# A change to a kernel

A Trainium2 kernel in raw Bass. Each change is traced through the code before it is run; then its result is given, and at the end why.

## The inputs

From the reference program:

~~~python
kernel_name = 'mk_vit_tower_postln_d1_tok_img256_r4_55465c'
~~~

The reference program's inputs, by name, type and shape:

~~~text
x: float32 [4, 1, 1024, 64]
L0_tok_d_gamma_batched: float32 [1024, 1024]
L0_tok_Wq: float32 [64, 64]
L0_tok_bq: float32 [64]
L0_tok_Wk: float32 [64, 64]
L0_tok_bk: float32 [64]
L0_tok_Wv: float32 [64, 64]
L0_tok_bv: float32 [64]
L0_tok_Wo: float32 [64, 64]
L0_tok_bo: float32 [64]
L0_tok_prelu_a: float32 []
L0_attn_W_in: float32 [64, 256]
L0_attn_b_in: float32 [256]
L0_attn_W_conv: float32 [128, 128]
L0_attn_b_conv: float32 [128]
L0_attn_A_log: float32 [128, 16]
L0_attn_W_bc: float32 [128, 32]
L0_attn_b_bc: float32 [32]
L0_attn_W_dt: float32 [128, 128]
L0_attn_b_dt: float32 [128]
L0_attn_W_out: float32 [128, 64]
L0_attn_b_out: float32 [64]
L0_ffn_route_id: int32 [64]
L0_ffn_Wi: float32 [128, 64]
L0_ffn_bi: float32 [128]
L0_ffn_Wr: float32 [2, 16, 128, 128]
L0_ffn_br: float32 [2, 16, 128]
L0_ffn_Ws: float32 [2, 1, 128, 128]
L0_ffn_bs: float32 [2, 1, 128]
L0_ffn_Wo: float32 [64, 128]
L0_ffn_bo: float32 [64]
~~~

## The kernel

This version passes the check below. Parts that the changes do not touch are left out, as marked.

~~~python
from contextlib import ExitStack
import concourse.bass as bass
from concourse import mybir
F32 = mybir.dt.float32
BF16 = mybir.dt.bfloat16
I32 = mybir.dt.int32
ALU = mybir.AluOpType
ACT = mybir.ActivationFunctionType
AX = mybir.AxisListType
P = 128
IMAGES = 4
T = 1024
D = 64
INNER = 128
STATES = 16
HID = 128
EXPERTS = 16
LAYERS = 2
HALF = T // 2
TILES = T // P
GROUPS = 64
GROUPS_IMG = GROUPS // IMAGES
GROUP = T // GROUPS_IMG
STEPS = STATES
EPS = 1e-5
USE_Q, USE_S, USE_CONV, USE_GATE, USE_BC, USE_DT = 0, 2, 18, 20, 22, 24
WORK_USES = 26
SCORES = []
# ... lines 29 to 63 stand in the diff
for _name, _cols in PACK:
    PACK_AT[_name] = (PACK_COLS, _cols)
    PACK_COLS += _cols
PACK_FIRST = PACK_AT["ident"][0]
def vit_layer(nc, xT, gammaT, packed, routed_w, route, out):
    with ExitStack() as ctx:
        def sb(name, shape, dt=F32):
            return ctx.enter_context(nc.sbuf_tensor(name, shape, dt))
        def ps(name, shape):
            return ctx.enter_context(nc.psum_tensor(name, shape, F32))
        def sem(name):
            return ctx.enter_context(nc.semaphore(name))
        pack = sb("pack", [P, PACK_COLS])
        gam = sb("gam", [P, TILES, T])
        expert_w = sb("expert_w", [P, LAYERS, EXPERTS + 1, HID])
        group_w = sb("group_w", [P, GROUPS_IMG, LAYERS, HID])
        wvo = sb("wvo", [P, D])
        wqk = sb("wqk", [P, P])
# ... lines 82 to 100 stand in the diff
        gate = sb("gate", [P, 2, T])
        delta = sb("delta", [P, 2, T])
        u = sb("u", [P, 2, T])
        ub = sb("ub", [P, 3, T])
        h = sb("h", [P, 3, T])
        c_row = sb("c_row", [P, 4, T])
# ... lines 107 to 120 stand in the diff
        acc_r = ps("acc_r", [P, HALF])
        tail = ps("tail", [P, HALF])
        bc_dram = nc.dram_tensor("bc_dram", (IMAGES, 2 * STATES, T), F32, kind="Internal").ap()
        def const(name, rows=P, row0=0):
            at, cols = PACK_AT[name]
            return pack[row0:row0 + rows, at:at + cols]
        ident = const("ident")
# ... lines 128 to 130 left out
        s_gam = [sem(f"gamma_loaded_{j}") for j in range(TILES)]
        s_x = sem("x_loaded")
        s_route = sem("route_loaded")
        s_rw = sem("expert_weights_loaded")
        s_ones = sem("ones_row_set")
        s_wvo = sem("folded_weights_ready")
# ... lines 137 to 142 stand in the diff
        s_cw = sem("combined_weights_ready")
        s_gw = [sem(f"group_weights_loaded_{g}") for g in range(2)]
        work_full = sem("work_full")
        work_read = sem("work_read")
        tail_full = sem("tail_full")
        tail_read = sem("tail_read")
        side_full = sem("side_full")
        side_read = sem("side_read")
        v_full = sem("v_full")
        v_ready = sem("v_ready")
        gv_done = sem("mixed_used")
        prelu_part = sem("prelu_parts")
# ... lines 155 to 161 stand in the diff
        decay_ready = sem("decay_ready")
        ub_ready = sem("ub_ready")
        scan_done = sem("scan_done")
        c_loaded = [sem(f"c_row_loaded_{i}") for i in range(4)]
# ... lines 166 to 180 stand in the diff
            return [(b, m) for b, m in ((p - 2, n + STEPS), (p - 1, n)) if 0 <= b < IMAGES and m < LAST_STEPS]
        def step_of(p, n):
            head = p + 1 if p + 1 < IMAGES else None
            scan = p if 0 <= p < IMAGES else None
            return head, scan, last_steps(p, n), STEPS * p + n
        def work_use(image, use):
            return WORK_USES * image + use
        def tail_use(image, use):
            return TAIL_SETUP + TAIL_USES * image + use
# ... lines 190 to 199 stand in the diff
        def tail_taken(image, use):
            _, _, read, before = tail_at(image, use)
# ... lines 202 to 213 stand in the diff
            sp.dma_start(x_in[0:D, :], xT[0]).then_inc(s_x, 16)
            sp.dma_start(gam[:, 0, :], gammaT[0:P, :]).then_inc(s_gam[0], 16)
            for j in range(1, TILES):
                sp.dma_start(gam[:, j, :], gammaT[j * P:(j + 1) * P, :]).then_inc(s_gam[j], 16)
            sp.dma_start(expert_w[:, :, 0:EXPERTS, :], routed_w).then_inc(s_rw, 16)
            def load_c(k):
                b, n = k // STEPS, k % STEPS
                if k >= 4:
                    sp.wait_ge(hc_ready, k - 3)
                sp.dma_start(c_row[:, k % 4, :], bc_dram[b, STATES + n, :].partition_broadcast(P))\
                    .then_inc(c_loaded[k % 4], 16)
            def load_b(k):
                b, n = k // STEPS, k % STEPS
                if n == 0:
                    sp.wait_ge(bc_stored, 16 * (b + 1))
                if k >= 3:
                    sp.wait_ge(ub_ready, k - 2)
                sp.dma_start(b_row[:, k % 3, :], bc_dram[b, n, :].partition_broadcast(P)).then_inc(b_loaded[k % 3], 16)
# ... lines 232 to 238 left out
            for p in PHASES:
                for n in range(STEPS):
                    head, scan, last, k = step_of(p, n)
                    if head is not None and n == 11 and head + 1 < IMAGES:
                        sp.wait_ge(work_full, work_use(head, USE_CONV))
                        sp.dma_start(x_in[0:D, :], xT[head + 1]).then_inc(s_x, 16)
                    if head is not None and n == 14:
                        sp.wait_ge(work_read, work_use(head, USE_BC) + 2)
                        sp.dma_start(bc_dram[head], mixed[0:2 * STATES, 0, :]).then_inc(bc_stored, 16)
# ... lines 248 to 251 left out
                    for b, m in last:
                        if m < 8:
                            if b == 0 and m == 0:
                                sp.wait_ge(s_rt, 5)
# ... lines 256 to 263 stand in the diff
                                    .then_inc(stored, 16)
            sp.wait_ge(stored, 32 * IMAGES)
        @block.tensor
        def _(pe):
            def warm_up(bank, operand, times):
                for _ in range(times):
                    nc.tensor.matmul(bank[:, 0:2 * INNER], operand[:, 0:P], operand, start=True, stop=True)
# ... lines 271 to 276 left out
            nc.tensor.matmul(tail[:, 320:321], const("w_conv"), const("b_main"), start=True, stop=True)\
                .then_inc(tail_full, 1)
            def begin_work(image, use):
                if work_use(image, use) >= 2:
                    pe.wait_ge(work_read, work_use(image, use) - 1)
            def begin_tail(image, use):
                _, _, read, before = tail_at(image, use)
# ... lines 284 to 295 left out
            def states_out(k):
# ... lines 297 to 300 left out
                for c in range(TILES):
                    mm = nc.tensor.matmul(acc_y[:, c * P:(c + 1) * P], hc[:, k % 2, c * P:(c + 1) * P], ident,
                                          start=(n == 0 and c % 4 == 0), stop=(n == STATES - 1), is_transpose=True,
                                          skip_group_check=True)
                mm.then_inc(hc_used, 1)
# ... lines 306 to 309 left out
                    pe.wait_ge(s_wvo, 1)
                project(b, USE_Q, wqk[:, :], x_in)
            def values(b):
# ... lines 313 to 319 stand in the diff
                mm.then_inc(v_full, 1)
            def head_part(b, n):
                for unit in SCORES[n - 1] if n else ():
# ... lines 323 to 325 left out
                    pe.wait_ge(work_read, work_use(b, USE_S + unit) + 1)
                    if j == 0:
                        pe.wait_ge(v_ready, b + 1)
                    for i in range(2):
                        mm = nc.tensor.matmul(acc_r[D * i:D * i + D, :], v_sb[:, j, :],
                                              mixed[:, j % 2, i * HALF:(i + 1) * HALF],
                                              start=(j == 0), stop=(j == TILES - 1), skip_group_check=True)
                    mm.then_inc(gv_done, 1)
# ... lines 334 to 350 left out
            def conv_product(b):
                warm_up(work, gam[:, 0, 0:2 * INNER], 3)
                pe.wait_ge(h_ready, b + 1)
# ... lines 354 to 356 left out
            def head_late(b, n):
# ... lines 358 to 361 left out
                if n == 11:
                    pe.wait_ge(work_read, work_use(b, USE_CONV) + 2)
                    project(b, USE_BC, const("w_bc"), xc)
            def head_early(b, n):
                if n == 12:
                    project(b, USE_DT, const("w_dt"), xc)
            def last_part(b, n, half_step):
# ... lines 369 to 378 stand in the diff
                    i = use - USE_YT
                    pe.wait_ge(y_read, b + 1)
# ... lines 381 to 398 stand in the diff
                    layer, i = (use - USE_L1) // 2, (use - USE_L1) % 2
                    if layer == 0:
                        pe.wait_ge(s_gw[i], 16 * 8 * (b + 1))
                    for g in range(8 * i, 8 * i + 8):
# ... lines 403 to 414 stand in the diff
            for p in PHASES:
                for n in range(STEPS):
                    head, scan, last, k = step_of(p, n)
                    for b, m in last:
# ... lines 419 to 423 left out
                    if head is not None:
                        head_part(head, n)
                    for b, m in last:
                        last_part(b, m, LATE)
# ... lines 428 to 444 stand in the diff
            act.dma_start(pack[:, 0:PACK_FIRST], packed[:, 0:PACK_FIRST]).then_inc(s_pack, 16)
            act.dma_start(pack[:, PACK_FIRST:], packed[:, PACK_FIRST:]).then_inc(s_pack2, 16)
            act.preload_act_table_set("natural_log_exp_and_others")
# ... lines 448 to 453 stand in the diff
                    act.wait_ge(delta_ready, b + 1)
                    if b == 0:
                        act.wait_ge(s_na, 1)
                if k:
                    act.wait_ge(scan_done, k)
                nc.scalar.activation(decay[:, :], delta[:, b % 2, :], ACT.Exp, scale=neg_a[:, n:n + 1])\
                    .then_inc(decay_ready, 1)
            def halves(b, use, dst, func, **kw):
                for i in range(2):
                    act.wait_ge(work_full, work_use(b, use + i) + 1)
                    nc.scalar.activation(dst[:, i * HALF:(i + 1) * HALF], work[:, i * HALF:(i + 1) * HALF], func, **kw)\
                        .then_inc(work_read, 1)
            def gates(b):
                if b >= 2:
                    act.wait_ge(*tail_taken(b - 2, USE_YT + 1))
                halves(b, USE_GATE, gate[:, b % 2, :], ACT.Silu, bias=const("b_gate"))
                act.preload_act_table_set("natural_log_exp_and_others")
            def queries(b):
                halves(b, USE_Q, qT, ACT.Copy)
            def head_part(b, n):
                if n == 0:
# ... lines 475 to 520 stand in the diff
                    nc.scalar.activation(f[:, i * HALF:(i + 1) * HALF], bank[:, :], ACT.Relu, bias=const("b_i"))\
                        .then_inc(tail_taken(b, use)[0], 1)
                if use in (USE_L2, USE_L2 + 1):
                    layer, i = 1, use - USE_L2
                    act.wait_ge(*tail_filled(b, use))
                    for g in range(8 * i, 8 * i + 8):
                        op = nc.scalar.activation(f[:, g * GROUP:(g + 1) * GROUP],
                                                  bank[:, (g % 8) * GROUP:(g % 8 + 1) * GROUP], ACT.Relu,
                                                  bias=group_b[:, layer, GROUPS_IMG * b + g:GROUPS_IMG * b + g + 1])
                    op.then_inc(tail_taken(b, use)[0], 1)
            queries(0)
# ... lines 532 to 542 stand in the diff
                        last_part(b, m, EARLY)
                    if head is not None:
                        head_part(head, n)
# ... lines 546 to 552 left out
        def _(pool):
            def combine_weights():
                pool.wait_ge(s_pack2, 16)
                for layer in range(LAYERS):
                    at = PACK_AT["w_s"][0] + layer * HID
# ... lines 558 to 561 left out
                for layer in range(LAYERS):
                    w = expert_w[:, layer, 0:EXPERTS, :]
                    nc.gpsimd.tensor_tensor(w, w, expert_w[:, layer, EXPERTS, :].unsqueeze(1)
                                            .broadcast_to([P, EXPERTS, HID]), ALU.add).then_inc(s_cw, 1)
                pool.wait_ge(s_cw, 2)
                pool.sem_inc(s_cw, 1)
            def drive(k):
                b, n = k // STEPS, k % STEPS
                if n == 0:
                    pool.wait_ge(u_ready, b + 1)
# ... lines 572 to 576 left out
            def weigh(k):
                pool.wait_ge(scan_done, k + 1)
                pool.wait_ge(c_loaded[k % 4], 16 * (k // 4 + 1))
                if k >= 2:
# ... lines 581 to 602 stand in the diff
                        combine_weights()
        @block.vector
        def _(dve):
            nc.vector.memset(w_mc[:, :, :], 0.0).then_inc(s_mc0, 1)
            nc.vector.memset(x_in[D:P, :], 0.0).then_inc(s_ones, 1)
            dve.wait_ge(s_ones, 1)
            nc.vector.memset(x_in[D:D + 1, :], 1.0).then_inc(s_ones, 1)
            dve.wait_ge(tail_full, 1)
            dve.wait_ge(s_pack, 16)
            nc.vector.tensor_copy(wqk[:, :], tail[:, D:D + P]).then_inc(s_wvo, 1)
            nc.vector.tensor_copy(wvo[:, :], tail[:, 0:D]).then_inc(s_wvo, 1)
# ... lines 614 to 617 left out
            nc.vector.tensor_tensor(b_mc[:, :], tail[:, 320:321], const("b_conv"), ALU.add).then_inc(s_wvo, 1)
# ... lines 619 to 622 left out
            def routes():
# ... lines 624 to 627 left out
                nc.vector.tensor_scalar(onehot[:, :], route_f[:, :], const("expert", EXPERTS), None, ALU.is_equal)\
# ... lines 629 to 631 left out
                nc.vector.scalar_tensor_tensor(out=route_ok[:, 1, :], in0=route_f[0:1, :], scalar=float(EXPERTS - 1),
                                               in1=route_ok[:, 0, :], op0=ALU.is_le, op1=ALU.mult).then_inc(s_rt, 1)
# ... lines 634 to 638 left out
                nc.vector.tensor_scalar(route_x[:, :], route_ok[:, 0, :], float(EXPERTS), None, ALU.add)\
                    .then_inc(s_rt, 1)
            def group_bias():
# ... lines 642 to 650 stand in the diff
                if k >= 3:
                    dve.wait_ge(hc_ready, k - 2)
                nc.vector.tensor_tensor_scan(h[:, k % 3, :], decay[:, :], ub[:, k % 3, :], 0.0,
                                             ALU.mult, ALU.add).then_inc(scan_done, 1)
            def head_part(b, n):
                for unit in SCORES[n]:
                    j, i = unit // 2, unit % 2
                    at = slice(i * HALF, (i + 1) * HALF)
                    if b == 0:
                        dve.wait_ge(s_gam[j], 16)
                    dve.wait_ge(work_full, work_use(b, USE_S + unit) + 1)
                    if b and unit == 0:
                        dve.wait_ge(bc_stored, 16 * b)
                    if b and unit == 2:
                        dve.wait_ge(u_ready, b)
                    if TILES * b + j >= 2 and i == 0:
                        dve.wait_ge(gv_done, TILES * b + j - 1)
# ... lines 668 to 724 stand in the diff
                if use in (USE_YT, USE_YT + 1):
                    at = slice((use - USE_YT) * HALF, (use - USE_YT + 1) * HALF)
                    dve.wait_ge(*tail_filled(b, use))
# ... lines 728 to 741 stand in the diff
                    for g in range(8 * i, 8 * i + 8):
                        at = GROUPS_IMG * b + g
                        op = nc.vector.tensor_scalar(f[:, g * GROUP:(g + 1) * GROUP],
# ... lines 745 to 778 stand in the diff
                        head_part(head, n)
                    if scan is not None:
                        scan_step(k)
                    if head is None:
                        for b, m in last:
                            last_part(b, m, EARLY)
                    for b, m in last:
# ... lines 786 to 791 stand in the diff
                            .then_inc(u_ready, 1)
                    if p == -1 and n == 1:
                        routes()
                    if p == -1 and n == 13:
                        group_bias()
def kernel(**inputs):
# ... lines 798 to 802 left out
    att = {n[len("L0_attn_"):]: v for n, v in a.items() if n.startswith("L0_attn_")}
    ffn = {n[len("L0_ffn_"):]: v for n, v in a.items() if n.startswith("L0_ffn_")}
    packed = np.zeros((P, PACK_COLS), np.float32)
    def place(name, value, row0=0, col0=0):
        at = PACK_AT[name][0] + col0
        packed[row0:row0 + value.shape[0], at:at + value.shape[1]] = value
# ... lines 809 to 822 left out
    for i in range(4):
        place("w_bc", att["W_bc"], 0, 2 * STATES * i)
        place("b_bc", att["b_bc"][:, None], 2 * STATES * i)
# ... lines 826 to 838 stand in the diff
        place("w_s", ffn["Ws"][layer, 0].T, 0, HID * layer)
    place("expert", np.arange(EXPERTS, dtype=np.float32)[:, None])
# ... lines 841 to 854 left out
~~~

## The check

Each version is built for the chip and then run in the instruction-level simulator with its race detector on. The run must end, and the outputs must be finite and agree with the reference within bounds. A version can fail by a data race, a semaphore race, a deadlock, NaN or inf, wrong values, a read of memory that it has not written, or a refusal by the build. The simulator fills memory that was never written with NaN and refuses most reads of bytes that still belong to an earlier tile. The race detector takes semaphore waits and drains, with what follows from them, as order. Queue order serves between TensorE's matmuls and transposes, except in the row-tile case below; on another engine it does not order a compute instruction's write after an earlier compute instruction's read, whatever the distance. It also counts as data races, when nothing orders them, two engines on one PSUM bank and 32-partition quadrant, reads included; two matmuls from different row tiles of one tiling mode into one bank and quadrant; and two Pool instructions in which different Q7 cores both read or both write the same 16 partitions, the cores being counted from each operand's start partition. A wait on an engine's compute instruction covers its earlier compute instructions. Most reads of SBUF or PSUM bytes last written under another tensor's name are refused, padding included.

## Change 1, to the kernel above

~~~diff
--- before.py
+++ after.py
@@ -29,35 +29,32 @@
 for _count in (0, 2, 2, 2, 2, 2, 2, 2, 2, 0, 0, 0, 0, 0, 0, 0):
     _first = sum(len(x) for x in SCORES)
     SCORES.append(range(_first, _first + _count))
-USE_YT, USE_OUT1, USE_X1, USE_H1, USE_F0, USE_L1, USE_L2, USE_OUT2 = 0, 2, 3, 4, 5, 7, 9, 11
-TAIL_USES = 12
+USE_YT, USE_OUT1, USE_VAR1, USE_F0, USE_L1, USE_L2, USE_OUT2, USE_VAR2, USE_ROWS = 0, 2, 3, 4, 6, 8, 10, 11, 12
+TAIL_USES = 13
 TAIL_SETUP = 2
 EARLY, LATE = 0, 1
 TAIL_AT = {
-    (2, LATE): USE_YT, (3, LATE): USE_YT + 1, (4, LATE): USE_OUT1, (5, LATE): USE_X1, (9, LATE): USE_H1,
-    (11, LATE): USE_F0, (12, LATE): USE_F0 + 1, (13, LATE): USE_L1, (14, LATE): USE_L1 + 1,
-    (15, LATE): USE_L2, (16, LATE): USE_L2 + 1, (17, LATE): USE_OUT2,
+    (2, LATE): USE_YT, (3, LATE): USE_YT + 1, (4, LATE): USE_OUT1, (5, LATE): USE_VAR1,
+    (7, LATE): USE_F0, (8, LATE): USE_F0 + 1, (9, LATE): USE_L1, (10, LATE): USE_L1 + 1,
+    (11, LATE): USE_L2, (12, LATE): USE_L2 + 1, (13, LATE): USE_OUT2, (14, LATE): USE_VAR2, (16, LATE): USE_ROWS,
 }
 TAIL_FROM = {
-    USE_OUT1: (USE_YT, USE_YT + 1), USE_X1: (USE_OUT1,), USE_F0: (USE_H1,), USE_F0 + 1: (USE_H1,),
-    USE_L1: (USE_F0,), USE_L1 + 1: (USE_F0 + 1,), USE_L2: (USE_L1,), USE_L2 + 1: (USE_L1 + 1,),
-    USE_OUT2: (USE_L2,),
+    USE_OUT1: (USE_YT, USE_YT + 1), USE_L1: (USE_F0,), USE_L1 + 1: (USE_F0 + 1,), USE_L2: (USE_L1,),
+    USE_L2 + 1: (USE_L1 + 1,), USE_OUT2: (USE_L2, USE_L2 + 1),
 }
-LN_AT = (6, 18)
 ALONE = IMAGES - 2
 TAIL_AT_ALONE = {
-    (2, LATE): USE_YT, (3, LATE): USE_YT + 1, (4, LATE): USE_OUT1, (5, LATE): USE_X1, (9, LATE): USE_H1,
-    (10, LATE): USE_F0, (11, EARLY): USE_F0 + 1, (11, LATE): USE_L1, (12, LATE): USE_L1 + 1,
-    (13, LATE): USE_L2, (14, LATE): USE_L2 + 1, (15, LATE): USE_OUT2,
+    (2, LATE): USE_YT, (3, EARLY): USE_YT + 1, (4, LATE): USE_OUT1, (5, LATE): USE_VAR1,
+    (7, EARLY): USE_F0, (7, LATE): USE_F0 + 1, (8, LATE): USE_L1, (9, LATE): USE_L1 + 1,
+    (10, LATE): USE_L2, (11, LATE): USE_L2 + 1, (12, LATE): USE_OUT2, (13, LATE): USE_VAR2, (15, LATE): USE_ROWS,
 }
-LN_AT_ALONE = (6, 16)
-LAST_STEPS = LN_AT[1] + 4
+LAST_STEPS = 19
 PACK = [
     ("wqb", P), ("wkb", P), ("wvb", P), ("wo_tok", D), ("w_main_t", 2 * D), ("w_conv", INNER), ("b_main", 1),
-    ("b_conv", 1), ("bo_tok", 1), ("prelu_a", 1), ("a_log", STATES),
+    ("b_conv", 1), ("bo_tok", 1), ("prelu_a", 1), ("eps", 1), ("a_log", STATES),
     ("ident", P), ("w_gate", 2 * INNER), ("b_gate", 1), ("w_bc", 4 * 2 * STATES), ("b_bc", 1),
-    ("w_dt", INNER), ("b_dt", 1), ("w_out", D), ("b_out", 1), ("w_i", HID), ("b_i", 1),
-    ("w_o", D), ("b_o", D), ("b_r", LAYERS * HID), ("b_s", LAYERS), ("w_s", LAYERS * HID), ("expert", 1),
+    ("w_dt", INNER), ("b_dt", 1), ("w_out_t", INNER), ("b_out", 1), ("w_i", HID), ("b_i", 1),
+    ("w_o_t", HID), ("b_o", 1), ("centre", P), ("average", P), ("b_r", LAYERS * HID), ("b_s", LAYERS), ("w_s", LAYERS * HID), ("expert", 1),
 ]
 PACK_AT = {}
 PACK_COLS = 0
@@ -82,19 +79,20 @@
         w_mc = sb("w_mc", [P, 2, INNER])
         b_mc = sb("b_mc", [P, 1])
         neg_a = sb("neg_a", [P, STATES])
+        neg_ba = sb("neg_ba", [P, 2])
         route_i = sb("route_i", [EXPERTS, GROUPS], I32)
         route_f = sb("route_f", [EXPERTS, GROUPS])
         onehot = sb("onehot", [EXPERTS, GROUPS])
         route_ok = sb("route_ok", [1, 2, GROUPS])
         route_x = sb("route_x", [1, GROUPS], I32)
         group_b = sb("group_b", [P, LAYERS, GROUPS])
-        ln_s = sb("ln_s", [P, 5, TILES])
+        w_out_c = sb("w_out_c", [P, D])
+        w_o_c = sb("w_o_c", [P, D])
+        b_c = sb("b_c", [P, 2])
         x_in = sb("x_in", [P, T])
         qT = sb("qT", [P, T])
-        sp_pos = sb("sp_pos", [P, T])
         v_sb = sb("v_sb", [P, TILES, D])
         mixed = sb("mixed", [P, 2, T])
-        pre = sb("pre", [P, 2, HALF])
         hT = sb("hT", [P, 2, HALF])
         bc = mixed[:, 0, :]
         xc = mixed[:, 1, :]
@@ -107,14 +105,13 @@
         b_row = sb("b_row", [P, 3, T])
         hc = sb("hc", [P, 2, T])
         y_t = sb("y_t", [P, T])
-        h1T = y_t[:, 0:HALF]
         ln_x = sb("ln_x", [P, HALF])
         ln_q = sb("ln_q", [P, HALF])
-        h1 = sb("h1", [P, HALF])
-        h1b = sb("h1b", [P, HALF])
+        h1T = sb("h1T", [P, HALF])
+        ln_y = sb("ln_y", [P, HALF])
+        res = sb("res", [P, HALF])
         f = sb("f", [P, T])
         yg = f
-        res = ln_q
         acc_y = ps("acc_y", [P, T])
         decay = ps("decay", [P, T])
         work = ps("work", [P, T])
@@ -137,6 +134,7 @@
         s_mc0 = sem("conv_weights_zeroed")
         s_ea = sem("exp_a_ready")
         s_na = sem("neg_a_ready")
+        s_neg = sem("negative_bias_and_slope_ready")
         s_rt = sem("route_steps")
         s_ri = sem("route_or_none_ready")
         s_ws = sem("shared_weights_ready")
@@ -155,7 +153,6 @@
         h_ready = sem("h_ready")
         bc_stored = sem("bc_stored")
         sp_step = sem("softplus_steps")
-        sp_pos_ready = sem("softplus_positive_ready")
         delta_ready = sem("delta_ready")
         u_ready = sem("u_ready")
         b_loaded = [sem(f"b_row_loaded_{i}") for i in range(3)]
@@ -166,15 +163,10 @@
         hc_ready = sem("hc_ready")
         hc_used = sem("hc_used")
         y_read = sem("y_read")
-        ln_sum = sem("ln_sum")
-        ln_cent = sem("ln_centred")
         ln_sq = sem("ln_squared")
-        ln_var = sem("ln_variance")
-        ln_std = sem("ln_variance_eps")
         ln_log = sem("ln_log_steps")
-        ln_pow = sem("ln_scale_ready")
         ln_out = sem("ln_out")
-        h1b_ready = sem("h1_with_bias")
+        rows_ready = sem("rows_ready")
         stored = sem("out_stored")
         PHASES = range(-1, IMAGES + 2)
         def last_steps(p, n):
@@ -190,10 +182,9 @@
         def tail_at(image, use):
             if image < ALONE:
                 return tail[:, :], tail_full, tail_read, tail_use(image, use)
-            before = TAIL_USES // 2 * (image - ALONE) + use // 2
             if use % 2 == 0:
-                return tail[:, :], tail_full, tail_read, tail_use(ALONE, 0) + before
-            return work[:, 0:HALF], side_full, side_read, before
+                return tail[:, :], tail_full, tail_read, tail_use(ALONE, 0) + 7 * (image - ALONE) + use // 2
+            return work[:, 0:HALF], side_full, side_read, 6 * (image - ALONE) + use // 2
         def tail_filled(image, use):
             _, full, _, before = tail_at(image, use)
             return full, before + 1
@@ -202,12 +193,11 @@
             return read, before + 1
         def tail_to_fill(image, n, half_step):
             return (TAIL_AT if image < ALONE else TAIL_AT_ALONE).get((n, half_step))
-        def ln_at(image):
-            return LN_AT if image < ALONE else LN_AT_ALONE
         def tail_to_read(image, n, half_step):
             return tail_to_fill(image, n, EARLY) if half_step == LATE else tail_to_fill(image, n - 1, LATE)
-        def bcast(ap, shape):
-            return ap.unsqueeze(2).broadcast_to(shape)
+        def norm_to_apply(image, n, half_step):
+            use = tail_to_read(image, n, EARLY) if half_step == LATE else tail_to_read(image, n - 1, LATE)
+            return use if use in (USE_VAR1, USE_VAR2) else None
         block = ctx.enter_context(nc.Block())
         @block.sync
         def _(sp):
@@ -256,8 +246,8 @@
                                 sp.wait_ge(s_cw, 3)
                             load_group(b, 2 * m)
                             load_group(b, 2 * m + 1)
-                        if m == ln_at(b)[1] + 3:
-                            sp.wait_ge(ln_out, 2 * b + 2)
+                        if m == LAST_STEPS - 1:
+                            sp.wait_ge(rows_ready, b + 1)
                             for i in range(2):
                                 sp.dma_start(out[b, i * HALF:(i + 1) * HALF, :].rearrange("(c t) d -> t c d", t=P),
                                              res[:, :].rearrange("p (c i d) -> p i c d", d=D, i=2)[:, i, :, :])\
@@ -313,7 +303,7 @@
                 if b == 0:
                     pe.wait_ge(s_wvo, 2)
                 else:
-                    pe.wait_ge(prelu_part, 2 * b)
+                    pe.wait_ge(h_ready, b)
                 for c in range(TILES):
                     mm = nc.tensor.matmul(acc_r[:, c * D:(c + 1) * D], x_in[:, c * P:(c + 1) * P],
                                           wvo[:, :], start=True, stop=True)
@@ -369,10 +359,6 @@
                 use = tail_to_fill(b, n, half_step)
                 if use is None:
                     return
-                if b == IMAGES - 1 and use == USE_H1:
-                    warm_up(decay, gam[:, 0, 0:2 * INNER], 7)
-                if b == IMAGES - 1 and use == USE_OUT2:
-                    warm_up(decay, gam[:, 0, 0:2 * INNER], 2)
                 begin_tail(b, use)
                 bank = tail_at(b, use)[0]
                 if use in (USE_YT, USE_YT + 1):
@@ -381,18 +367,17 @@
                     for c in range(4 * i, 4 * i + 4):
                         mm = nc.tensor.transpose(bank[:, (c % 4) * P:(c % 4 + 1) * P], y_t[:, c * P:(c + 1) * P], ident)
                 elif use == USE_OUT1:
+                    nc.tensor.matmul(bank[:, :], const("centre"), hT[:, b % 2, :], start=True, stop=False,
+                                     skip_group_check=True)
                     for i in range(2):
-                        mm = nc.tensor.matmul(bank[D * i:D * i + D, :], const("w_out"), yg[:, i * HALF:(i + 1) * HALF],
-                                              start=True, stop=True, skip_group_check=True)
-                elif use == USE_X1:
-                    for c in range(TILES // 2):
-                        mm = nc.tensor.transpose(bank[:, c * P:(c + 1) * P], yg[:, c * P:(c + 1) * P], ident)
-                elif use == USE_H1:
-                    pe.wait_ge(ln_out, 2 * b + 1)
-                    for c in range(TILES // 2):
-                        mm = nc.tensor.transpose(bank[:, c * P:(c + 1) * P], h1[:, c * P:(c + 1) * P], ident)
+                        mm = nc.tensor.matmul(bank[D * i:D * i + D, :], w_out_c[:, :], yg[:, i * HALF:(i + 1) * HALF],
+                                              start=False, stop=True, skip_group_check=True)
+                elif use in (USE_VAR1, USE_VAR2):
+                    pe.wait_ge(ln_sq, 2 * b + (1 if use == USE_VAR1 else 2))
+                    mm = nc.tensor.matmul(bank[:, :], const("average"), ln_q[:, :], start=True, stop=True)
                 elif use in (USE_F0, USE_F0 + 1):
                     i = use - USE_F0
+                    pe.wait_ge(ln_out, 2 * b + 1)
                     mm = nc.tensor.matmul(bank[:, :], const("w_i", D, D * i), h1T[D * i:D * i + D, :],
                                           start=True, stop=True)
                 elif use in (USE_L1, USE_L1 + 1, USE_L2, USE_L2 + 1):
@@ -403,12 +388,15 @@
                         mm = nc.tensor.matmul(bank[:, (g % 8) * GROUP:(g % 8 + 1) * GROUP], group_w[:, g, layer, :],
                                               f[:, g * GROUP:(g + 1) * GROUP], start=True, stop=True)
                 elif use == USE_OUT2:
-                    for c in range(TILES):
-                        if b >= ALONE and c == (TILES // 2 if b == IMAGES - 1 else 0):
-                            pe.wait_ge(*tail_taken(b, USE_L2 + 1))
-                        at = (2 * (c % 4) + c // 4) * D
-                        mm = nc.tensor.matmul(bank[:, at:at + D], f[:, c * P:(c + 1) * P], const("w_o"),
-                                              start=True, stop=True)
+                    nc.tensor.matmul(bank[:, :], const("centre"), h1T[:, :], start=True, stop=False,
+                                     skip_group_check=True)
+                    for i in range(2):
+                        mm = nc.tensor.matmul(bank[D * i:D * i + D, :], w_o_c[:, :], f[:, i * HALF:(i + 1) * HALF],
+                                              start=False, stop=True, skip_group_check=True)
+                elif use == USE_ROWS:
+                    pe.wait_ge(ln_out, 2 * b + 2)
+                    for c in range(TILES // 2):
+                        mm = nc.tensor.transpose(bank[:, c * P:(c + 1) * P], ln_y[:, c * P:(c + 1) * P], ident)
                 mm.then_inc(tail_filled(b, use)[0], 1)
             queries(0)
             values(0)
@@ -428,17 +416,21 @@
                     if head is not None:
                         scores(head, n)
                         head_late(head, n)
-                    if n == STEPS - 2 and p + 2 < IMAGES:
+                    if n == STEPS - 1 and p + 2 < IMAGES:
                         queries(p + 2)
-                    if n == (STEPS - 2 if p == -1 else STEPS - 1) and p + 2 < IMAGES:
                         values(p + 2)
                     if p == -1 and n == 13:
                         pe.wait_ge(s_rt, 2)
                         pe.wait_ge(tail_read, 1)
                         for layer in range(LAYERS):
-                            mm = nc.tensor.matmul(tail[:, layer * GROUPS:(layer + 1) * GROUPS],
+                            nc.tensor.matmul(tail[:, layer * GROUPS:(layer + 1) * GROUPS],
                                                   const("b_r", EXPERTS)[:, layer * HID:(layer + 1) * HID],
                                                   onehot[:, :], start=True, stop=True)
+                        centre64 = const("centre", D)[:, 0:D]
+                        nc.tensor.matmul(tail[:, 128:192], const("w_out_t", D), centre64, start=True, stop=True)
+                        nc.tensor.matmul(tail[:, 192:256], const("w_o_t", D), centre64, start=True, stop=True)
+                        nc.tensor.matmul(tail[:, 256:257], const("centre"), const("b_out"), start=True, stop=True)
+                        mm = nc.tensor.matmul(tail[:, 257:258], const("centre"), const("b_o"), start=True, stop=True)
                         mm.then_inc(tail_full, 1)
         @block.scalar
         def _(act):
@@ -448,6 +440,8 @@
             act.dma_start(route_i[:, :], route.partition_broadcast(EXPERTS)).then_inc(s_route, 16)
             act.wait_ge(s_pack, 16)
             nc.scalar.activation(neg_a[:, :], const("a_log"), ACT.Exp).then_inc(s_ea, 1)
+            at = PACK_AT["bo_tok"][0]
+            nc.scalar.activation(neg_ba[:, :], pack[:, at:at + 2], ACT.Copy, scale=-1.0).then_inc(s_neg, 1)
             def decay_of(k):
                 b, n = k // STEPS, k % STEPS
                 if n == 0:
@@ -475,46 +469,67 @@
                     act.wait_ge(v_full, b + 1)
                     nc.scalar.activation(v_sb[:, :, :], acc_r[:, :].rearrange("p (c d) -> p c d", d=D), ACT.Copy)\
                         .then_inc(v_ready, 1)
+                if n == 9:
+                    act.wait_ge(gv_done, TILES * (b + 1))
+                    if b >= 2:
+                        act.wait_ge(*tail_filled(b - 2, USE_OUT1))
+                    nc.scalar.activation(hT[:, b % 2, :], acc_r[:, :], ACT.Relu, bias=const("bo_tok"))\
+                        .then_inc(prelu_part, 1)
+                    if b == 0:
+                        act.wait_ge(s_neg, 1)
+                    nc.scalar.activation(acc_r[:, :], acc_r[:, :], ACT.Relu, bias=neg_ba[:, 0:1], scale=-1.0)\
+                        .then_inc(prelu_part, 1)
                 if n == 10:
                     act.preload_act_table_set("silu_and_others")
                     if b == 0:
                         act.wait_ge(s_wvo, 5)
                         act.wait_ge(s_pack2, 16)
                     halves(b, USE_CONV, xc, ACT.Silu, bias=b_mc[:, :])
+                    gates(b)
+                if n == 12:
+                    halves(b, USE_BC, bc, ACT.Identity, bias=const("b_bc"))
                 if n == 13:
                     if b >= 2:
                         act.wait_ge(decay_ready, STEPS * (b - 1))
+                        act.wait_ge(u_ready, b - 1)
                     for i in range(2):
-                        act.wait_ge(sp_pos_ready, 2 * b + i + 1)
+                        act.wait_ge(work_full, work_use(b, USE_DT + i) + 1)
                         at = slice(i * HALF, (i + 1) * HALF)
                         nc.scalar.activation(delta[:, b % 2, at], work[:, at], ACT.Abs, bias=const("b_dt"))\
-                            .then_inc(work_read, 1)
-                    act.wait_ge(work_read, work_use(b, USE_DT) + 2)
+                            .then_inc(sp_step, 1)
+                        nc.scalar.activation(work[:, at], work[:, at], ACT.Relu, bias=const("b_dt"))\
+                            .then_inc(sp_step, 1)
+                    act.wait_ge(sp_step, 6 * b + 4)
                     nc.scalar.activation(delta[:, b % 2, :], delta[:, b % 2, :], ACT.Exp, scale=-1.0)\
                         .then_inc(sp_step, 1)
             def last_part(b, n, half_step):
                 if (n, half_step) == (1, LATE):
                     act.wait_ge(hc_used, STEPS * (b + 1))
                     nc.scalar.activation(y_t[:, :], acc_y[:, :], ACT.Copy).then_inc(y_read, 1)
-                if half_step == LATE and n in ln_at(b):
-                    if n == ln_at(b)[0]:
-                        act.wait_ge(*tail_taken(b, USE_X1))
-                    else:
-                        act.wait_ge(ln_cent, b + 1)
+                use = tail_to_read(b, n, half_step)
+                bank = None if use is None else tail_at(b, use)[0]
+                if use in (USE_OUT1, USE_OUT2):
+                    count = 2 * b + (use == USE_OUT2)
+                    act.wait_ge(*tail_filled(b, use))
+                    if count:
+                        act.wait_ge(ln_out, count)
+                    bias = b_c[:, 0:1] if use == USE_OUT1 else b_c[:, 1:2]
+                    nc.scalar.activation(ln_q[:, :], bank[:, :], ACT.Square, bias=bias).then_inc(ln_sq, 1)
+                    nc.scalar.activation(ln_x[:, :], bank[:, :], ACT.Identity, bias=bias)\
+                        .then_inc(tail_taken(b, use)[0], 1)
+                if use in (USE_VAR1, USE_VAR2):
+                    count = 2 * b + (use == USE_VAR2)
+                    act.wait_ge(*tail_filled(b, use))
+                    nc.scalar.activation(bank[:, :], bank[:, :], ACT.Ln, bias=const("eps")).then_inc(ln_log, 1)
+                    act.wait_ge(ln_log, 2 * count + 1)
+                    nc.scalar.activation(bank[:, :], bank[:, :], ACT.Exp, scale=-0.5).then_inc(ln_log, 1)
+                if use == USE_ROWS:
+                    act.wait_ge(*tail_filled(b, use))
                     if b:
                         act.wait_ge(stored, 32 * b)
-                    nc.scalar.activation(ln_q[:, :], ln_x[:, :], ACT.Square).then_inc(ln_sq, 1)
-                if half_step == EARLY and n - 2 in ln_at(b):
-                    count = 2 * b + ln_at(b).index(n - 2)
-                    act.wait_ge(ln_std, count + 1)
-                    nc.scalar.activation(ln_s[:, 3, :], ln_s[:, 2, :], ACT.Ln).then_inc(ln_log, 1)
-                    act.wait_ge(ln_log, 2 * count + 1)
-                    nc.scalar.activation(ln_s[:, 3, :], ln_s[:, 3, :], ACT.Exp, scale=-0.5).then_inc(ln_log, 1)
-                use = tail_to_read(b, n, half_step)
-                bank = None if use is None else tail_at(b, use)[0]
-                if use == USE_H1:
-                    act.wait_ge(*tail_filled(b, use))
-                    nc.scalar.activation(h1T, bank[:, :], ACT.Copy).then_inc(tail_taken(b, use)[0], 1)
+                    nc.scalar.activation(res[:, :], bank[:, :], ACT.Copy).then_inc(rows_ready, 1)
+                    act.wait_ge(rows_ready, b + 1)
+                    act.sem_inc(tail_taken(b, use)[0], 1)
                 if use in (USE_F0, USE_F0 + 1):
                     i = use - USE_F0
                     act.wait_ge(*tail_filled(b, use))
@@ -532,11 +547,9 @@
             for p in PHASES:
                 for n in range(STEPS):
                     head, scan, last, k = step_of(p, n)
-                    if head is not None and n == 11:
-                        gates(head)
                     if head is not None and n == 14:
                         b = head
-                        act.wait_ge(sp_step, 2 * b + 1)
+                        act.wait_ge(sp_step, 6 * b + 5)
                         nc.scalar.activation(delta[:, b % 2, :], delta[:, b % 2, :], ACT.Ln, bias=1.0)\
                             .then_inc(sp_step, 1)
                     for b, m in last:
@@ -581,22 +594,11 @@
                     pool.wait_ge(hc_used, k - 1)
                 nc.gpsimd.tensor_tensor(hc[:, k % 2, :], h[:, k % 3, :], c_row[:, k % 4, :], ALU.mult)\
                     .then_inc(hc_ready, 1)
-            def last_part(b, n):
-                if n == 10:
-                    pool.wait_ge(ln_out, 2 * b + 1)
-                    if b:
-                        pool.wait_ge(*tail_taken(b - 1, USE_OUT2))
-                    nc.gpsimd.tensor_tensor(h1b[:, :].rearrange("p (c d) -> p c d", d=D),
-                                            h1[:, :].rearrange("p (c d) -> p c d", d=D),
-                                            const("b_o").unsqueeze(1).broadcast_to([P, TILES, D]), ALU.add)\
-                        .then_inc(h1b_ready, 1)
             for p in PHASES:
                 for n in range(STEPS):
                     head, scan, last, k = step_of(p, n)
                     if 0 <= k - 1 < STEPS * IMAGES:
                         weigh(k - 1)
-                    for b, m in last:
-                        last_part(b, m)
                     if 0 <= k + 1 < STEPS * IMAGES:
                         drive(k + 1)
                     if p == -1 and n == 10:
@@ -642,9 +644,11 @@
                 dve.wait_ge(tail_full, 2)
                 for layer in range(LAYERS):
                     at = PACK_AT["b_s"][0] + layer
-                    op = nc.vector.tensor_scalar(group_b[:, layer, :], tail[:, layer * GROUPS:(layer + 1) * GROUPS],
+                    nc.vector.tensor_scalar(group_b[:, layer, :], tail[:, layer * GROUPS:(layer + 1) * GROUPS],
                                                  pack[:, at:at + 1], None, ALU.add)
-                op.then_inc(tail_read, 1)
+                nc.vector.tensor_copy(w_out_c[:, :], tail[:, 128:192])
+                nc.vector.tensor_copy(w_o_c[:, :], tail[:, 192:256])
+                nc.vector.tensor_copy(b_c[:, :], tail[:, 256:258]).then_inc(tail_read, 1)
             def scan_step(k):
                 dve.wait_ge(ub_ready, k + 1)
                 dve.wait_ge(decay_ready, k + 1)
@@ -668,57 +672,17 @@
                     nc.vector.tensor_tensor(mixed[:, j % 2, at], gam[:, j, at], work[:, at], ALU.mult)\
                         .then_inc(work_read, 1)
             def prelu(b):
-                dve.wait_ge(gv_done, TILES * (b + 1))
-                for i, op in enumerate((ALU.min, ALU.max)):
-                    nc.vector.tensor_scalar(pre[:, i, :], acc_r[:, :], const("bo_tok"), 0.0, ALU.add, op)\
-                        .then_inc(prelu_part, 1)
                 dve.wait_ge(prelu_part, 2 * b + 2)
-                if b >= 2:
-                    dve.wait_ge(*tail_taken(b - 2, USE_OUT1))
-                nc.vector.scalar_tensor_tensor(out=hT[:, b % 2, :], in0=pre[:, 0, :], scalar=const("prelu_a"),
-                                               in1=pre[:, 1, :], op0=ALU.mult, op1=ALU.add).then_inc(h_ready, 1)
-            def states(b):
+                nc.vector.scalar_tensor_tensor(out=hT[:, b % 2, :], in0=acc_r[:, :], scalar=neg_ba[:, 1:2],
+                                               in1=hT[:, b % 2, :], op0=ALU.mult, op1=ALU.add).then_inc(h_ready, 1)
+            def step_sizes(b):
+                dve.wait_ge(sp_step, 6 * b + 6)
                 for i in range(2):
-                    dve.wait_ge(work_full, work_use(b, USE_BC + i) + 1)
-                    dve.wait_ge(work_read, work_use(b, USE_BC + i))
                     at = slice(i * HALF, (i + 1) * HALF)
-                    nc.vector.tensor_scalar(bc[:, at], work[:, at], const("b_bc"), None, ALU.add).then_inc(work_read, 1)
-            def step_sizes(b):
-                if b:
-                    dve.wait_ge(delta_ready, b)
-                for i in range(2):
-                    dve.wait_ge(work_full, work_use(b, USE_DT + i) + 1)
-                    at = slice(i * HALF, (i + 1) * HALF)
-                    nc.vector.tensor_scalar(sp_pos[:, at], work[:, at], const("b_dt"), 0.0, ALU.add, ALU.max)\
-                        .then_inc(sp_pos_ready, 1)
-            def rows(ap):
-                return ap.rearrange("p (c d) -> p c d", d=D)
-            def norm(count, part, dst, src=None):
-                x3 = rows(ln_x[:, :])
-                if part == 0:
-                    nc.vector.tensor_reduce(ln_s[:, 0, :], src, AX.X, ALU.add).then_inc(ln_sum, 1)
-                    dve.wait_ge(ln_sum, count + 1)
-                    nc.vector.scalar_tensor_tensor(out=x3, in0=bcast(ln_s[:, 0, :], [P, TILES, D]), scalar=-1.0 / D,
-                                                   in1=src, op0=ALU.mult, op1=ALU.add)\
-                        .then_inc(tail_taken(count // 2, USE_X1)[0] if count % 2 == 0 else ln_cent, 1)
-                if part == 1:
-                    dve.wait_ge(ln_sq, count + 1)
-                    nc.vector.tensor_reduce(ln_s[:, 1, :], rows(ln_q[:, :]), AX.X, ALU.add).then_inc(ln_var, 1)
-                    dve.wait_ge(ln_var, count + 1)
-                    nc.vector.tensor_scalar(ln_s[:, 2, :], ln_s[:, 1, :], 1.0 / D, EPS, ALU.mult, ALU.add)\
-                        .then_inc(ln_std, 1)
-                if part == 2:
-                    v, r, t = ln_s[:, 2, :], ln_s[:, 3, :], ln_s[:, 4, :]
-                    dve.wait_ge(ln_log, 2 * count + 2)
-                    nc.vector.tensor_tensor(t, r, r, ALU.mult).then_inc(ln_pow, 1)
-                    dve.wait_ge(ln_pow, 3 * count + 1)
-                    nc.vector.scalar_tensor_tensor(out=t, in0=t, scalar=-0.5, in1=v, op0=ALU.mult, op1=ALU.mult)\
-                        .then_inc(ln_pow, 1)
-                    dve.wait_ge(ln_pow, 3 * count + 2)
-                    nc.vector.scalar_tensor_tensor(out=r, in0=t, scalar=1.5, in1=r, op0=ALU.add, op1=ALU.mult)\
-                        .then_inc(ln_pow, 1)
-                    dve.wait_ge(ln_pow, 3 * count + 3)
-                    nc.vector.tensor_tensor(dst, x3, bcast(ln_s[:, 3, :], [P, TILES, D]), ALU.mult).then_inc(ln_out, 1)
+                    nc.vector.tensor_tensor(delta[:, b % 2, at], work[:, at], delta[:, b % 2, at], ALU.add)\
+                        .then_inc(work_read, 1)
+                dve.wait_ge(work_read, work_use(b, USE_DT) + 2)
+                dve.sem_inc(delta_ready, 1)
             def last_part(b, n, half_step):
                 use = tail_to_read(b, n, half_step)
                 bank = None if use is None else tail_at(b, use)[0]
@@ -728,14 +692,6 @@
                     dve.wait_ge(work_read, work_use(b, USE_GATE) + 2)
                     nc.vector.tensor_tensor(yg[:, at], gate[:, b % 2, at], bank[:, :], ALU.mult)\
                         .then_inc(tail_taken(b, use)[0], 1)
-                if use == USE_OUT1:
-                    dve.wait_ge(*tail_filled(b, use))
-                    nc.vector.scalar_tensor_tensor(out=yg[:, 0:HALF], in0=bank[:, :], scalar=const("b_out"),
-                                                   in1=hT[:, b % 2, :], op0=ALU.add, op1=ALU.add)\
-                        .then_inc(tail_taken(b, use)[0], 1)
-                if use == USE_X1:
-                    dve.wait_ge(*tail_filled(b, use))
-                    norm(2 * b, 0, None, rows(bank[:, :]))
                 if use in (USE_L1, USE_L1 + 1):
                     i = use - USE_L1
                     dve.wait_ge(*tail_filled(b, use))
@@ -745,34 +701,22 @@
                                                      bank[:, (g % 8) * GROUP:(g % 8 + 1) * GROUP],
                                                      group_b[:, 0, at:at + 1], 0.0, ALU.add, ALU.max)
                     op.then_inc(tail_taken(b, use)[0], 1)
-                if use == USE_OUT2:
-                    dve.wait_ge(*tail_filled(b, use))
-                    dve.wait_ge(h1b_ready, b + 1)
-                    nc.vector.tensor_tensor(ln_x[:, :], bank[:, :], h1b[:, :], ALU.add)\
-                        .then_inc(tail_taken(b, use)[0], 1)
-                    dve.wait_ge(*tail_taken(b, use))
-                    norm(2 * b + 1, 0, None, rows(ln_x[:, :]))
-                if (n, half_step) == (ln_at(b)[0] + 1, LATE):
-                    norm(2 * b, 1, None)
-                if (n, half_step) == (ln_at(b)[0] + 3, EARLY):
-                    if b:
-                        dve.wait_ge(h1b_ready, b)
-                    norm(2 * b, 2, rows(h1[:, :]))
-                if (n, half_step) == (ln_at(b)[1] + 1, LATE):
-                    norm(2 * b + 1, 1, None)
-                if (n, half_step) == (ln_at(b)[1] + 3, EARLY):
-                    norm(2 * b + 1, 2, rows(res[:, :]))
+                use = norm_to_apply(b, n, half_step)
+                if use is not None:
+                    count = 2 * b + (use == USE_VAR2)
+                    bank = tail_at(b, use)[0]
+                    dve.wait_ge(ln_log, 2 * count + 2)
+                    if use == USE_VAR1 and b:
+                        dve.wait_ge(*tail_filled(b - 1, USE_OUT2))
+                    if use == USE_VAR2 and b:
+                        dve.wait_ge(*tail_filled(b - 1, USE_ROWS))
+                    nc.vector.tensor_tensor(h1T[:, :] if use == USE_VAR1 else ln_y[:, :], ln_x[:, :], bank[:, :],
+                                            ALU.mult).then_inc(ln_out, 1)
+                    dve.wait_ge(ln_out, count + 1)
+                    dve.sem_inc(tail_taken(b, use)[0], 1)
             for p in PHASES:
                 for n in range(STEPS):
                     head, scan, last, k = step_of(p, n)
-                    if head is not None and n == 12:
-                        states(head)
-                    if head is not None and n == 13:
-                        step_sizes(head)
-                    if head is not None and n == 15:
-                        dve.wait_ge(sp_step, 2 * head + 2)
-                        nc.vector.tensor_tensor(delta[:, head % 2, :], delta[:, head % 2, :], sp_pos[:, :], ALU.add)\
-                            .then_inc(delta_ready, 1)
                     if head is not None:
                         for b, m in last:
                             last_part(b, m, EARLY)
@@ -786,6 +730,8 @@
                         last_part(b, m, LATE)
                     if head is not None and n == 9:
                         prelu(head)
+                    if head is not None and n == 14:
+                        step_sizes(head)
                     if head is not None and n == 15:
                         dve.wait_ge(delta_ready, head + 1)
                         nc.vector.tensor_tensor(u[:, head % 2, :], delta[:, head % 2, :], xc, ALU.mult)\
@@ -826,13 +772,16 @@
     place("w_dt", att["W_dt"])
     place("b_dt", att["b_dt"][:, None])
     place("a_log", att["A_log"])
-    place("w_out", att["W_out"])
+    place("w_out_t", att["W_out"].T)
+    place("w_o_t", ffn["Wo"])
     for i in range(2):
         place("b_out", att["b_out"][:, None], D * i)
+        place("b_o", ffn["bo"][:, None], D * i)
+        place("centre", np.eye(D, dtype=np.float32) - np.float32(1.0 / D), D * i, D * i)
+        place("average", np.full((D, D), 1.0 / D, np.float32), D * i, D * i)
         place("w_i", ffn["Wi"].T, D * i)
     place("b_i", ffn["bi"][:, None])
-    place("w_o", ffn["Wo"].T)
-    place("b_o", np.broadcast_to(ffn["bo"], (P, D)))
+    place("eps", np.full((P, 1), EPS, np.float32))
     for layer in range(LAYERS):
         place("b_r", ffn["br"][layer], 0, HID * layer)
         place("b_s", ffn["bs"][layer, 0][:, None], 0, layer)
~~~

### Trace

**1. Hunks in order.**
- `TAIL_AT`, `TAIL_FROM`, `TAIL_AT_ALONE`: tail uses go from 12 to 13, with new VAR1, VAR2 and ROWS; `LAST_STEPS` becomes 19.
- `PACK`: adds `eps`, `w_out_t`, `w_o_t`, `centre`, `average`, and narrows `b_o`.
- SBUF: adds `neg_ba`, `w_out_c`, `w_o_c`, `b_c`, `h1T`, `ln_y` and a separate `res`; drops `sp_pos`, `pre`, `ln_s`, `h1`, `h1b`.
- Semaphores: adds `s_neg` and `rows_ready`; several `ln_*` ones go.
- `tail_at`: new counts for the two alternating banks.
- SP: the store waits on `rows_ready`.
- PE: `values` waits on `h_ready`; OUT1, VAR, OUT2 and ROWS are new matmuls; setup forms centred weights in `tail[:, 128:258]`.
- ACT: computes `neg_ba`, PReLU parts in `hT` and `acc_r`, softplus parts in `delta` and `work`, BC, the norm's Square/Identity/Ln/Exp, and the rows copy.
- Pool: loses `last_part`.
- DVE: new `prelu`, `step_sizes` and norm application.
- Host: places the new constants.

**2. Tail counts.** Uses 0..12 give even uses 0,2,...,12, seven, and odd uses 1,...,11, six. `tail_at` uses `7 * (image - ALONE) + use // 2` and `6 * (image - ALONE) + use // 2`. The first image alone ends at 6 and 5, and the next starts at 7 and 6. With `TAIL_USES = 13`, `tail_use(ALONE, 0)` is 2 + 26 = 28, following image 1's last, 27. The counts agree.

**3. Folded weights.** `w_out_t` is `W_out.T`, 64 rows by 128 columns, against `centre64`, 64 by 64: the result is [128, 64] in `tail[:, 128:192]`. `w_o_t` likewise fills 192:256, and the two biases fill columns 256 and 257. All lie in one 512-column bank, and nothing accumulates across them. DVE copies them and puts `tail_read` on the last copy; a wait on that covers the earlier ones. Closed.

**4. OUT1 accumulation.** `const("centre")` times `hT` writes all 128 partitions with `start=True`; the two half products then use `start=False` on partitions 0..63 and 64..127. By the Trainium skill's PSUM page, the first clears the bank's bits and sets its columns, so the later ones add. `centre` is block diagonal, so each half of `hT` is centred separately. OUT2 follows the same form. Closed.

**5. Norm chain.** ACT writes `ln_q` and `ln_x` from the bank. `pe.wait_ge(ln_sq, ...)` precedes VAR. Ln runs in place, `act.wait_ge(ln_log, 2 * count + 1)` orders Exp after it, and DVE waits for `2 * count + 2`. The next overwrite of `ln_x` waits with `act.wait_ge(ln_out, count)`. `eps` lies before `ident` in `PACK`, so `s_pack` covers it. Closed.

**6. PReLU arithmetic and first writes.** `bo_tok` and `prelu_a` are adjacent columns, so `neg_ba` holds -bo and -a. The two ACT results are relu(x + bo) and relu(-x - bo); DVE forms relu(x + bo) - a·relu(-x - bo), the right value. `act.wait_ge(s_neg, 1)` orders the read of `neg_ba` after its write.

**7. PReLU ordering on ACT.** Phase -1, n = 9, b = 0:
`nc.scalar.activation(hT[:, b % 2, :], acc_r[:, :], ACT.Relu, bias=const("bo_tok"))` reads all of `acc_r` and increments `prelu_part` to 1.
`nc.scalar.activation(acc_r[:, :], acc_r[:, :], ACT.Relu, bias=neg_ba[:, 0:1], scale=-1.0)` then writes all of `acc_r`.
Is the write ordered after the first instruction's read? The only wait between them is `act.wait_ge(s_neg, 1)`, met by an ACT instruction issued before the first Relu, so it says nothing of that Relu's completion. For b = 1, 2, 3 there is no wait at all. The first `prelu_part` increment is waited on only by DVE, at `2 * b + 2`, after both. The pair is a write after an earlier read on ACT, which the check does not order by the queue. ScalarE is a strict FIFO in the Trainium skill's TensorE page, but that speaks of issue; the checker's rule decides. This is a data race on `acc_r`, at every image.

**8. Softplus, n = 13.** Abs reads `work[:, at]` into `delta`; the next instruction is `nc.scalar.activation(work[:, at], work[:, at], ACT.Relu, ...)`. No wait stands between, and `act.wait_ge(sp_step, 6 * b + 4)` comes after both halves. The same kind of race exists here on `work`. The counts themselves fit: four parts, Exp 5, Ln 6, matching `6 * b + 5` and `6 * b + 6`.

**9. `work_read` across engines.** DT is now incremented by DVE and Q by ACT. Q's first half can be filled once DT's first half is read. Whether ACT's Q increment is ordered after DVE's second DT increment depends on where ACT calls `queries`, and that is in left-out lines. No verdict rests on it.

**10. Values and `acc_r`.** `pe.wait_ge(h_ready, b)` makes the next image's `values` follow DVE's last read of `acc_r`. Closed.

**11. Build and progress.** SBUF falls: `sp_pos` (4 KiB) and `pre` (4 KiB) go, while `PACK` grows 322 columns, under 1.3 KiB. Pool no longer increments the removed `h1b_ready`, and the DVE waits on it go as well. PE's n = 13 setup waits `tail_read` 1, given by the early DVE copies. No cycle appears in the printed lines before n = 9.

**12. Weighing.** The unordered pair of step 7 is present on every schedule and is met at the first image's n = 9. Step 8 repeats it at n = 13. The possible semaphore issue of step 9 comes later. The forecast is a data race in which ACT's in-place Relu writes `acc_r` unordered after ACT's earlier read of it.

Verdict before the run: it fails with a data race (chance of passing: 6 in 100).

### Result

The version failed with a semaphore race.

~~~text
SemaphoreRace: Activation (I-2756) increments semaphore 126:work_read from 26 to 27 and is not ordered after DVE (I-3726)'s wait for it >= 26, which can be met by DVE (I-3724) (incremented it to 26) and also by this update: on hardware the wait may pass after either.
~~~

## Trying a fix

Step 9 asked about this order and left it open: Activation's 26-to-27 increment is image 1's first Q half; DVE's wait for 26 counts its two DT increments, and Q inherits only 25. ACT must wait for 26, which also protects PE's count. Steps 7 and 8 name unordered writes; waits close those too.

~~~diff
--- before.py
+++ after.py
@@ -464,4 +464,6 @@
                 act.preload_act_table_set("natural_log_exp_and_others")
             def queries(b):
+                if b:
+                    act.wait_ge(work_read, work_use(b, USE_Q))
                 halves(b, USE_Q, qT, ACT.Copy)
             def head_part(b, n):
@@ -478,4 +480,5 @@
                     if b == 0:
                         act.wait_ge(s_neg, 1)
+                    act.wait_ge(prelu_part, 2 * b + 1)
                     nc.scalar.activation(acc_r[:, :], acc_r[:, :], ACT.Relu, bias=neg_ba[:, 0:1], scale=-1.0)\
                         .then_inc(prelu_part, 1)
@@ -498,4 +501,5 @@
                         nc.scalar.activation(delta[:, b % 2, at], work[:, at], ACT.Abs, bias=const("b_dt"))\
                             .then_inc(sp_step, 1)
+                        act.wait_ge(sp_step, 6 * b + 2 * i + 1)
                         nc.scalar.activation(work[:, at], work[:, at], ACT.Relu, bias=const("b_dt"))\
                             .then_inc(sp_step, 1)
~~~

ACT's Q increment now follows all 26 increments per image that DVE and PE count. Q's fill already needs the first DT half read, and DVE issues the second with no wait between, so no cycle arises. The other waits count ACT's own earlier instructions: prelu_part 2b+1, sp_step 6b+1 and 6b+3. No space or count changes. The risk left is another hidden fault, perhaps in the new tail chain. Chance of passing: 70 in 100.

The patched version passed the check.

The run confirms that with the three waits the check passes; the patched version was not run on a chip. ACT's wait for `work_use(b, USE_Q)` cures the fault, giving up an overlap: the Q copy no longer starts before DVE's second DT add has finished. The `prelu_part` and `sp_step` waits hold each in-place Relu behind ACT's earlier read, more order than this fault needs; no printed run tests them alone.

## Why change 1 failed

The message gives the rule: an increment not ordered after a wait must not be able to meet it in place of the intended one. Before the change ACT made the DT increments itself, so its own order protected them. A chip is exposed too: `dve.sem_inc(delta_ready, 1)` could fire with the second half of `delta` unfinished. Wrong values on a chip: not run.

The trace in hindsight. Step 9 reached the right semaphore, then stopped: "that is in left-out lines. No verdict rests on it." It never tested DVE's wait for 26 against the printed `begin_work`. The target of 25 for use 26, with `.then_inc(work_read, 1)` in `halves`, gives ACT as a second source of a counted increment. Step 9 was right that the place of ACT's call matters: `act.wait_ge(delta_ready, b + 1)` in `decay_of` would order the increment if ACT passed it first. The message shows that nothing does, and the open question should have weighed in the verdict.

Step 7 staked the verdict on a data race on `acc_r`, and step 12 ranked that pair and step 8's pair on `work` above step 9. The run of the failing version reported neither, but a semaphore race. The patched version adds a wait to both pairs, so its pass does not show that either one needed it, and it settles nothing about a chip.

To carry over. When increments of a shared counter move to another engine, check each exact-count wait: find how early the next use's increment is released by the buffer's own waits, here one use short of the full count.
